# A change to a kernel

A Trainium2 kernel in Tile for eight cores. Each change is traced through the code before it is run; then its result is given, and at the end why.

## The inputs

From the reference program:

~~~python
kernel_name = 'mk_prb_d1_jaxref_r4_b561d4'
_drawn_inputs = setup_float32
def setup_float32(seed: int=0):
    np.random.seed(seed)
    _w = jnp.asarray
    def _L0_attn_setup():
        import jax, jax.numpy as jnp
        import numpy as np
        D_MODEL = 512
        NUM_HEADS = 16
        DK = D_MODEL // NUM_HEADS
        key = jax.random.key(0)
        kx, kq, kk, kv, ko = jax.random.split(key, 5)
        s = 1.0 / np.sqrt(D_MODEL)
        return {'x': jax.random.normal(kx, (4, 512, D_MODEL), dtype=jnp.float32), 'Wq': jax.random.normal(kq, (D_MODEL, D_MODEL), dtype=jnp.float32) * s, 'Wk': jax.random.normal(kk, (D_MODEL, D_MODEL), dtype=jnp.float32) * s, 'Wv': jax.random.normal(kv, (D_MODEL, D_MODEL), dtype=jnp.float32) * s, 'Wo': jax.random.normal(ko, (D_MODEL, D_MODEL), dtype=jnp.float32) * s}
    _L0_attn_in = _L0_attn_setup()
    def _L0_ffn_setup():
        import jax, jax.numpy as jnp
        import numpy as np
        B, S, H, I = (1, 64, 512, 1536)
        def _quantized_matmul(x, w, scale):
            wq = w.astype(jnp.float8_e4m3fn).astype(x.dtype)
            y = jnp.einsum('bsi,io->bso', x, wq)
            return y * scale
        key = jax.random.key(0)
        ks = jax.random.split(key, 7)
        return {'x': jax.random.normal(ks[0], (B, S, H), dtype=jnp.float32), 'gate_w': jax.random.normal(ks[1], (H, I), dtype=jnp.float32) * 0.02, 'up_w': jax.random.normal(ks[2], (H, I), dtype=jnp.float32) * 0.02, 'down_w': jax.random.normal(ks[3], (I, H), dtype=jnp.float32) * 0.02, 'gate_scale': jax.random.uniform(ks[4], (I,), dtype=jnp.float32, minval=0.5, maxval=1.5), 'up_scale': jax.random.uniform(ks[5], (I,), dtype=jnp.float32, minval=0.5, maxval=1.5), 'down_scale': jax.random.uniform(ks[6], (H,), dtype=jnp.float32, minval=0.5, maxval=1.5)}
    _L0_ffn_in = _L0_ffn_setup()
    _d = {'L0_attn_x': _L0_attn_in['x'], 'L0_attn_Wq': _L0_attn_in['Wq'], 'L0_attn_Wk': _L0_attn_in['Wk'], 'L0_attn_Wv': _L0_attn_in['Wv'], 'L0_attn_Wo': _L0_attn_in['Wo'], 'L0_ffn_gate_w': _L0_ffn_in['gate_w'], 'L0_ffn_up_w': _L0_ffn_in['up_w'], 'L0_ffn_down_w': _L0_ffn_in['down_w'], 'L0_ffn_gate_scale': _L0_ffn_in['gate_scale'], 'L0_ffn_up_scale': _L0_ffn_in['up_scale'], 'L0_ffn_down_scale': _L0_ffn_in['down_scale']}
    _x0 = _d['L0_attn_x']
    _d['L0_attn_x'] = jax.random.normal(jax.random.fold_in(jax.random.key(0), 1), (4, 1024, 512), dtype=_x0.dtype)
    del _x0
    return _d
def setup_float32(seed=0):
    import zlib
    import numpy as np
    out = dict(_drawn_inputs(seed))
    spreads = {}
    factors = {}
    for name, (base, spread) in spreads.items():
        noise = np.random.default_rng([zlib.crc32(name.encode()), seed]).standard_normal(out[name].shape)
        drawn = base * np.exp(spread * noise) if base else spread * noise
        out[name] = jnp.asarray(drawn.astype(out[name].dtype))
    for name, factor in factors.items():
        out[name] = (out[name] * factor).astype(out[name].dtype)
    return out
def setup_inputs():
    return {k: jnp.asarray(v).astype(jnp.bfloat16) for k, v in setup_float32(0).items()}
~~~

## The kernel

This version passes the check below.

~~~python
from concourse import mybir
import concourse.bass as bass
from concourse.masks import make_identity
BF = mybir.dt.bfloat16
F32 = mybir.dt.float32
I16 = mybir.dt.int16
ALU = mybir.AluOpType
ACT = mybir.ActivationFunctionType
GROUPS = [list(range(8))]
def input_shard_spec():
    return {
        "L0_attn_x": (("core_a", "core_b"), None, None),
        "L0_attn_Wq": ("hbm", None),
        "L0_attn_Wk": ("hbm", None),
        "L0_attn_Wv": ("hbm", None),
        "L0_ffn_gate_w": (("core_a", "core_b"), "hbm"),
        "L0_ffn_up_w": (("core_a", "core_b"), "hbm"),
        "L0_ffn_down_w": (("core_a", "core_b"), "hbm"),
        "L0_ffn_gate_scale": ("hbm",),
        "L0_ffn_up_scale": ("hbm",),
        "L0_ffn_down_scale": ("hbm",),
    }
ROUNDS = {
    0: [[(0, 0, 0, 512)], [(1, 128, 0, 384), (3, 384, 384, 128)], [(2, 256, 0, 256)]],
    1: [[(0, 0, 0, 512)], [(1, 0, 0, 512)], [(2, 0, 0, 512)], [(3, 0, 0, 512)], [(4, 0, 0, 512)],
        [(5, 128, 0, 384), (7, 384, 384, 128)], [(6, 256, 0, 256)]],
}
def kernel(tc, ins, outs):
    nc = tc.nc
    x = ins["L0_attn_x"]
    out = outs[0]
    pid = nc.partition_id()
    h = pid % 2
    peer = (pid + 1 - 2 * h).with_bounds(min_val=0, max_val=7)
    import contextlib
    with contextlib.ExitStack() as st:
        sb = st.enter_context(tc.tile_pool(name="sb", bufs=1))
        work = st.enter_context(tc.tile_pool(name="work", bufs=3))
        ppool = st.enter_context(tc.tile_pool(name="pp", bufs=7))
        ps = st.enter_context(tc.tile_pool(name="ps", bufs=3, space=bass.MemoryType.PSUM))
        pss = st.enter_context(tc.tile_pool(name="pss", bufs=1, space=bass.MemoryType.PSUM))
        psa = st.enter_context(tc.tile_pool(name="psa", bufs=1, space=bass.MemoryType.PSUM))
        early_st = contextlib.ExitStack()
        early = early_st.enter_context(tc.tile_pool(name="early", bufs=1))
        x_sb = sb.tile([128, 8, 512], BF, name="x_sb")
        for i in range(4):
            nc.sync.dma_start(out=x_sb[:, 2 * i:2 * i + 2, :],
                              in_=x[0, 256 * i:256 * i + 256, :].rearrange("(t p) d -> p t d", p=128))
        wnat = {}
        for n in ("Wq", "Wk", "Wv"):
            wnat[n] = early.tile([128, 2, 512], BF, name=n + "n")
            nc.scalar.dma_start(out=wnat[n][:], in_=ins["L0_attn_" + n][:, :].rearrange("(t p) d -> p t d", p=128))
        gl = early.tile([128, 768], BF, name="gl")
        ul = early.tile([128, 768], BF, name="ul")
        dl = early.tile([128, 3, 256], BF, name="dl")
        nc.gpsimd.dma_start(out=gl[:], in_=ins["L0_ffn_gate_w"][:, :])
        nc.gpsimd.dma_start(out=ul[:], in_=ins["L0_ffn_up_w"][:, :])
        nc.gpsimd.dma_start(out=dl[:], in_=ins["L0_ffn_down_w"][:, :].rearrange("(a p) d -> p a d", p=128))
        gsb = early.tile([128, 768], BF, name="gsb")
        usb = early.tile([128, 768], BF, name="usb")
        dsb = early.tile([128, 256], BF, name="dsb")
        nc.sync.dma_start(out=gsb[:], in_=ins["L0_ffn_gate_scale"][:].partition_broadcast(128))
        nc.sync.dma_start(out=usb[:], in_=ins["L0_ffn_up_scale"][:].partition_broadcast(128))
        nc.sync.dma_start(out=dsb[:], in_=ins["L0_ffn_down_scale"][:].partition_broadcast(128))
        won = early.tile([128, 4, 2, 256], BF, name="won")
        wo_v = ins["L0_attn_Wo"][:, :].rearrange("(t p) d -> p t d", p=128)
        nc.sync.dma_start(out=won[:, :, 0, :], in_=wo_v[:, :, bass.ds(h * 256, 256)])
        nc.sync.dma_start(out=won[:, :, 1, :], in_=wo_v[:, :, bass.ds((1 - h) * 256, 256)])
        ident = sb.tile([128, 128], BF, name="ident")
        make_identity(nc, ident[:])
        mhalf = sb.tile([128, 1], F32, name="mhalf")
        nc.gpsimd.memset(mhalf[:], -0.5)
        gq = sb.tile([128, 768], BF, name="gq")
        uq = sb.tile([128, 768], BF, name="uq")
        dq = sb.tile([128, 3, 256], BF, name="dq")
        gw = sb.tile([128, 8, 768], BF, name="gw")
        uw = sb.tile([128, 8, 768], BF, name="uw")
        dw = sb.tile([128, 8, 768], BF, name="dw")
        snd = [sb.tile([128, 256], BF, name=f"snd{j}") for j in range(4)]
        rcv = [sb.tile([128, 8, 256], BF, name=f"rcv{j}") for j in range(4)]
        osb = [sb.tile([128, 512], BF, name=f"osb{j}") for j in range(4)]
        og = [sb.tile([128, 8, 512], BF, name=f"og{j}") for j in range(4)]
        shared = [t[:] for t in (gw, uw, dw, *rcv, *og)]
        cc = st.enter_context(tc.collective(replica_groups=GROUPS, shared_outs=shared, sems=11))
        def bcast(dst, src, k):
            inc = cc.remote_dma_broadcast_einops(dst, src, remote_sem=cc.sems[k], repeat="R p f -> S p R f")
            cc.wait_inc(cc.sems[k], 16, acquire=[dst])
        ei = [0]
        def evac(dst, src):
            ei[0] += 1
            if ei[0] % 2:
                nc.vector.tensor_copy(dst, src)
            else:
                nc.scalar.copy(dst, src)
        wT = {}
        def transpose_w(n):
            wT[n] = sb.tile([128, 4, 256], BF, name=n + "T")
            for o in range(2):
                p = ps.tile([128, 4, 128], BF, name="tp", tag="ps")
                for k in range(4):
                    nc.tensor.transpose(p[:, k, :], wnat[n][:, o, 128 * k:128 * k + 128], ident[:])
                evac(wT[n][:, :, 128 * o:128 * o + 128], p[:])
        xnT = sb.tile([128, 4, 1024], BF, name="xnT")
        xown = sb.tile([128, 4, 4, 128], BF, name="xown")
        def ln(t):
            s6 = work.tile([128, 6], F32, name="s6")
            nc.vector.bn_stats(s6[:], x_sb[:, t, :])
            mv = work.tile([128, 2], F32, name="mv")
            nc.vector.bn_aggr(mv[:], s6[:])
            ve = work.tile([128, 1], F32, name="ve")
            nc.vector.tensor_scalar(ve[:], mv[:, 1:2], 1e-5, None, op0=ALU.add)
            rs = work.tile([128, 1], F32, name="rs")
            nc.gpsimd.tensor_tensor(rs[:], ve[:], mhalf[:], op=ALU.pow)
            xn = work.tile([128, 512], BF, name="xn")
            nc.vector.tensor_scalar(xn[:], x_sb[:, t, :], mv[:, 0:1], rs[:], op0=ALU.subtract, op1=ALU.mult)
            p = ps.tile([128, 4, 128], BF, name="tp", tag="ps")
            for k in range(4):
                nc.tensor.transpose(p[:, k, :], xn[:, 128 * k:128 * k + 128], ident[:])
            evac(xnT[:, :, 128 * t:128 * t + 128], p[:])
        QT = [sb.tile([128, 1024], BF, name=f"QT{g}") for g in range(2)]
        KT = [sb.tile([128, 1024], BF, name=f"KT{g}") for g in range(2)]
        V = sb.tile([128, 8, 8, 33], BF, name="V")
        nc.gpsimd.memset(V[:, :, :, 32:33], 1.0)
        def qk(n, dst, g, c):
            p = ps.tile([128, 512], F32, name="mm", tag="ps")
            for k in range(4):
                nc.tensor.matmul(p[:], lhsT=wT[n][:, k, 128 * g:128 * g + 128], rhs=xnT[:, k, 512 * c:512 * c + 512],
                                 start=(k == 0), stop=(k == 3))
            evac(dst[g][:, 512 * c:512 * c + 512], p[:])
        def vproj(t):
            p = ps.tile([128, 256], F32, name="mmv", tag="ps")
            for k in range(4):
                nc.tensor.matmul(p[:], lhsT=xnT[:, k, 128 * t:128 * t + 128], rhs=wT["Wv"][:, k, :],
                                 start=(k == 0), stop=(k == 3))
            evac(V[:, t, :, 0:32], p[:].rearrange("p (h d) -> p h d", h=8))
        MAGIC = float(1.5 * 2.0 ** 20)
        def quant(dst, src, scale, nm):
            e = early.tile([128, 768], I16, name="qe")
            nc.vector.tensor_scalar(e[:], src.bitcast(I16), 0x7F80, None, op0=ALU.bitwise_and)
            e2 = early.tile([128, 768], BF, name="qe2")
            nc.vector.tensor_scalar(e2[:], e[:].bitcast(BF), 2.0 ** -6, MAGIC, op0=ALU.max, op1=ALU.mult)
            t = early.tile([128, 768], F32, name="qt")
            nc.vector.tensor_tensor(t[:], src, e2[:], op=ALU.add)
            r = early.tile([128, 768], BF, name="qr")
            nc.vector.tensor_tensor(r[:], t[:], e2[:], op=ALU.subtract)
            rv = r[:].rearrange("p (a c) -> p a c", a=3) if nm == "d" else r[:]
            nc.vector.tensor_tensor(dst, rv, scale, op=ALU.mult)
        Pt = {}
        def scores(g, c):
            for ri, rnd in enumerate(ROUNDS[c]):
                s = pss.tile([128, 4, 512], F32, name="sc")
                for (kt, qo, po, w) in rnd:
                    for hh in range(4):
                        r = slice(32 * hh, 32 * hh + 32)
                        nc.tensor.matmul(s[:, hh, po:po + w], lhsT=KT[g][r, 128 * kt:128 * kt + 128],
                                         rhs=QT[g][r, 512 * c + qo:512 * c + qo + w], start=True, stop=True)
                wt = sum(z[3] for z in rnd)
                pt = ppool.tile([128, 4, 512], BF, name="pt")
                nc.scalar.activation(out=pt[:, :, 0:wt], in_=s[:, :, 0:wt], func=ACT.Exp, scale=float(32 ** -0.5))
                for (kt, qo, po, w) in rnd:
                    if kt >= 4 * c:
                        nc.gpsimd.affine_select(out=pt[:, :, po:po + 128], in_=pt[:, :, po:po + 128],
                                                pattern=[[0, 4], [1, 128]], compare_op=ALU.is_ge, fill=0.0,
                                                base=0, channel_multiplier=-1)
                    Pt[g, c, kt] = (pt, po - qo)
        an = {}
        def av(g, t):
            c = t // 4
            p = psa.tile([128, 4, 33], F32, name="av")
            for hh in range(4):
                for kt in range(t + 1):
                    pt, d = Pt[g, c, kt]
                    q0 = 128 * (t - 4 * c) + d
                    nc.tensor.matmul(p[:, hh, :], lhsT=pt[:, hh, q0:q0 + 128], rhs=V[:, kt, 4 * g + hh, :],
                                     start=(kt == 0), stop=(kt == t))
            rc = work.tile([128, 4, 1], F32, name="rc")
            nc.vector.reciprocal(rc[:], p[:, :, 32:33])
            a = work.tile([128, 4, 32], BF, name="an", bufs=12)
            an[g, t] = a
            nc.vector.tensor_tensor(a[:], p[:, :, 0:32], rc[:].to_broadcast([128, 4, 32]), op=ALU.mult)
        keep = {}
        ratt = {}
        def exchange(j):
            p = ps.tile([128, 2, 2, 128], BF, name="tpa", tag="ps")
            for b in range(2):
                for g in range(2):
                    nc.tensor.transpose(p[:, b, g, :], an[g, 2 * j + b][:].rearrange("p h d -> p (h d)"), ident[:])
            pv = p[:].rearrange("p b g q -> p b (g q)")
            keep[j] = late.tile([128, 256], BF, name=f"keep{j}")
            nc.vector.tensor_copy(snd[j][:].unsqueeze(1), pv[:, bass.ds(1 - h, 1), :])
            nc.vector.tensor_copy(keep[j][:].unsqueeze(1), pv[:, bass.ds(h, 1), :])
            bcast(rcv[j][:], snd[j][:], 3 + j)
            ratt[j] = late.tile([128, 256], BF, name=f"ratt{j}")
            nc.vector.tensor_copy(ratt[j][:].unsqueeze(1), rcv[j][:, bass.ds(peer, 1), :])
        hT = []
        gwv = gw[:].rearrange("p (k s) c -> p k s c", k=4)
        uwv = uw[:].rearrange("p (k s) c -> p k s c", k=4)
        dwv = dw[:].rearrange("p (r s) (a c) -> p r a s c", r=4, a=3)
        xo = xown[:].rearrange("p k j t -> p k (j t)")
        def ffn_h(m):
            hf, cc0 = m // 6, (m % 6) * 128
            pg = ps.tile([128, 512], F32, name="mmg", tag="ps")
            for k in range(4):
                nc.tensor.matmul(pg[:], lhsT=gwv[:, k, hf, cc0:cc0 + 128], rhs=xo[:, k, :], start=(k == 0), stop=(k == 3))
            pu = ps.tile([128, 512], F32, name="mmu", tag="ps")
            for k in range(4):
                nc.tensor.matmul(pu[:], lhsT=uwv[:, k, hf, cc0:cc0 + 128], rhs=xo[:, k, :], start=(k == 0), stop=(k == 3))
            th = work.tile([128, 512], F32, name="th", bufs=2)
            nc.scalar.activation(out=th[:], in_=pg[:], func=ACT.Tanh, scale=0.5)
            sg = work.tile([128, 512], F32, name="sg", bufs=2)
            nc.vector.scalar_tensor_tensor(sg[:], th[:], 1.0, pg[:], op0=ALU.add, op1=ALU.mult)
            nc.vector.scalar_tensor_tensor(hT[m][:], sg[:], 0.5, pu[:], op0=ALU.mult, op1=ALU.mult)
        def final(j):
            p = ps.tile([128, 512], F32, name="mmo", tag="ps")
            for m in range(12):
                nc.tensor.matmul(p[:].rearrange("p (s c) -> p s c", s=2), lhsT=hT[m][:, 128 * j:128 * j + 128],
                                 rhs=dwv[:, m // 3, m % 3, :, :], start=(m == 0), stop=False)
            for k in range(4):
                src = keep[j] if k < 2 else ratt[j]
                nc.tensor.matmul(p[:], lhsT=src[:, 128 * (k % 2):128 * (k % 2) + 128], rhs=WoT[:, k, :],
                                 start=False, stop=(k == 3))
            nc.vector.tensor_tensor(osb[j][:].unsqueeze(1), p[:].unsqueeze(1), x_sb[:, bass.ds(2 * j + h, 1), :], op=ALU.add)
            bcast(og[j][:], osb[j][:], 7 + j)
            ov = out[:, 256 * j:256 * j + 256, :].rearrange("b (s p) d -> p b s d", p=128)
            for q in range(2):
                nc.sync.dma_start(out=ov[:, :, q, :], in_=og[j][:].rearrange("p (b s) d -> p b s d", s=2)[:, :, q, :])
        transpose_w("Wq")
        transpose_w("Wk")
        for t in range(4):
            ln(t)
        for g in range(2):
            qk("Wq", QT, g, 0)
            qk("Wk", KT, g, 0)
        transpose_w("Wv")
        scores(0, 0)
        quant(gq[:], gl[:], gsb[:], "g")
        bcast(gw[:], gq[:], 0)
        quant(uq[:], ul[:], usb[:], "u")
        bcast(uw[:], uq[:], 1)
        for t in range(4):
            vproj(t)
        for t in range(4, 8):
            ln(t)
        scores(1, 0)
        for t in range(4):
            av(0, t)
        dlf = dl[:].rearrange("p a c -> p (a c)")
        quant(dq[:], dlf, dsb[:].unsqueeze(1).to_broadcast([128, 3, 256]), "d")
        bcast(dw[:], dq[:].rearrange("p a c -> p (a c)"), 2)
        for k in range(4):
            nc.vector.tensor_copy(xown[:, k].unsqueeze(2),
                                  xnT[:, k, :].rearrange("p (j s t) -> p j s t", j=4, s=2)[:, :, bass.ds(h, 1), :])
        WoT = sb.tile([128, 4, 512], BF, name="WoT")
        for o in range(4):
            p = ps.tile([128, 4, 128], BF, name="tp", tag="ps")
            wn = won[:, o].rearrange("p s c -> p (s c)")
            for k in range(4):
                nc.tensor.transpose(p[:, k, :], wn[:, 128 * k:128 * k + 128], ident[:])
            evac(WoT[:, :, 128 * o:128 * o + 128], p[:])
        early_st.close()
        late = st.enter_context(tc.tile_pool(name="late", bufs=1, reuse_waits="tile"))
        hT.extend(late.tile([128, 512], BF, name=f"hT{m}") for m in range(12))
        for g in range(2):
            qk("Wq", QT, g, 1)
            qk("Wk", KT, g, 1)
        for t in range(4, 8):
            vproj(t)
        for t in range(4):
            av(1, t)
        exchange(0)
        exchange(1)
        scores(0, 1)
        for m in range(0, 6):
            ffn_h(m)
        for t in range(4, 8):
            av(0, t)
        scores(1, 1)
        for m in range(6, 12):
            ffn_h(m)
        for t in range(4, 8):
            av(1, t)
        exchange(2)
        exchange(3)
        final(0)
        final(1)
        final(2)
        final(3)
~~~

## The check

Each version is built for the chip and then run in the instruction-level simulator with its race detector on. The run must end, and the outputs must be finite and agree with the reference within bounds. A version can fail by a data race, a semaphore race, a deadlock, NaN or inf, wrong values, a read of memory that it has not written, or a refusal by the build. The simulator fills memory that was never written with NaN and refuses most reads of bytes that still belong to an earlier tile. Tile gives a tile its slot at its first write; tiles of one tag take their slots in the order in which the code first writes them, while other ready work may be reordered; a deadlock over slots is found when the kernel is built.

## Change 1, to the kernel above

~~~diff
--- before.py
+++ after.py
@@ -1,6 +1,8 @@
+import contextlib
 from concourse import mybir
 import concourse.bass as bass
 from concourse.masks import make_identity
+from concourse.libnrt import PhysicalAddress, get_dma_mask_from_physical, logical_to_physical_core_id
 BF = mybir.dt.bfloat16
 F32 = mybir.dt.float32
 I16 = mybir.dt.int16
@@ -25,51 +27,70 @@
     1: [[(0, 0, 0, 512)], [(1, 0, 0, 512)], [(2, 0, 0, 512)], [(3, 0, 0, 512)], [(4, 0, 0, 512)],
         [(5, 128, 0, 384), (7, 384, 384, 128)], [(6, 256, 0, 256)]],
 }
+def phys_of(arm, r):
+    return logical_to_physical_core_id(arm.logical - arm.logical % 8 + r, arm.node_id_4, trn_type="TRN2")
+def route(arm, src, dst):
+    return get_dma_mask_from_physical(phys_of(arm, src), phys_of(arm, dst))
+def ones_in(mask):
+    return bin(mask).count("1")
 def kernel(tc, ins, outs):
+    with tc.manual_schedule(engines=None):
+        kernel_body(tc, ins, outs)
+def kernel_body(tc, ins, outs):
     nc = tc.nc
     x = ins["L0_attn_x"]
     out = outs[0]
-    pid = nc.partition_id()
-    h = pid % 2
-    peer = (pid + 1 - 2 * h).with_bounds(min_val=0, max_val=7)
-    import contextlib
     with contextlib.ExitStack() as st:
         sb = st.enter_context(tc.tile_pool(name="sb", bufs=1))
         work = st.enter_context(tc.tile_pool(name="work", bufs=3))
-        ppool = st.enter_context(tc.tile_pool(name="pp", bufs=7))
+        ppool = st.enter_context(tc.tile_pool(name="pp", bufs=10))
         ps = st.enter_context(tc.tile_pool(name="ps", bufs=3, space=bass.MemoryType.PSUM))
         pss = st.enter_context(tc.tile_pool(name="pss", bufs=1, space=bass.MemoryType.PSUM))
         psa = st.enter_context(tc.tile_pool(name="psa", bufs=1, space=bass.MemoryType.PSUM))
         early_st = contextlib.ExitStack()
         early = early_st.enter_context(tc.tile_pool(name="early", bufs=1))
         x_sb = sb.tile([128, 8, 512], BF, name="x_sb")
-        for i in range(4):
-            nc.sync.dma_start(out=x_sb[:, 2 * i:2 * i + 2, :],
-                              in_=x[0, 256 * i:256 * i + 256, :].rearrange("(t p) d -> p t d", p=128))
-        wnat = {}
-        for n in ("Wq", "Wk", "Wv"):
-            wnat[n] = early.tile([128, 2, 512], BF, name=n + "n")
-            nc.scalar.dma_start(out=wnat[n][:], in_=ins["L0_attn_" + n][:, :].rearrange("(t p) d -> p t d", p=128))
+        wnat = {n: early.tile([128, 2, 512], BF, name=n + "n") for n in ("Wq", "Wk", "Wv")}
+        def loadx(eng, t, n):
+            eng.dma_start(out=x_sb[:, t:t + n, :],
+                          in_=x[0, 128 * t:128 * (t + n), :].rearrange("(t p) d -> p t d", p=128))
+        def loadw(eng, n):
+            eng.dma_start(out=wnat[n][:], in_=ins["L0_attn_" + n][:, :].rearrange("(t p) d -> p t d", p=128))
+        loadx(nc.sync, 0, 1)
+        loadw(nc.scalar, "Wq")
+        loadx(nc.sync, 1, 1)
+        loadw(nc.scalar, "Wk")
+        loadx(nc.sync, 2, 1)
+        loadx(nc.sync, 3, 1)
         gl = early.tile([128, 768], BF, name="gl")
         ul = early.tile([128, 768], BF, name="ul")
         dl = early.tile([128, 3, 256], BF, name="dl")
-        nc.gpsimd.dma_start(out=gl[:], in_=ins["L0_ffn_gate_w"][:, :])
-        nc.gpsimd.dma_start(out=ul[:], in_=ins["L0_ffn_up_w"][:, :])
-        nc.gpsimd.dma_start(out=dl[:], in_=ins["L0_ffn_down_w"][:, :].rearrange("(a p) d -> p a d", p=128))
         gsb = early.tile([128, 768], BF, name="gsb")
         usb = early.tile([128, 768], BF, name="usb")
         dsb = early.tile([128, 256], BF, name="dsb")
-        nc.sync.dma_start(out=gsb[:], in_=ins["L0_ffn_gate_scale"][:].partition_broadcast(128))
-        nc.sync.dma_start(out=usb[:], in_=ins["L0_ffn_up_scale"][:].partition_broadcast(128))
-        nc.sync.dma_start(out=dsb[:], in_=ins["L0_ffn_down_scale"][:].partition_broadcast(128))
         won = early.tile([128, 4, 2, 256], BF, name="won")
         wo_v = ins["L0_attn_Wo"][:, :].rearrange("(t p) d -> p t d", p=128)
-        nc.sync.dma_start(out=won[:, :, 0, :], in_=wo_v[:, :, bass.ds(h * 256, 256)])
-        nc.sync.dma_start(out=won[:, :, 1, :], in_=wo_v[:, :, bass.ds((1 - h) * 256, 256)])
+        nc.sync.dma_start(out=gl[:], in_=ins["L0_ffn_gate_w"][:, :])
+        nc.sync.dma_start(out=gsb[:], in_=ins["L0_ffn_gate_scale"][:].partition_broadcast(128))
+        loadx(nc.sync, 4, 2)
+        loadw(nc.sync, "Wv")
+        nc.sync.dma_start(out=ul[:], in_=ins["L0_ffn_up_w"][:, :])
+        nc.sync.dma_start(out=usb[:], in_=ins["L0_ffn_up_scale"][:].partition_broadcast(128))
+        loadx(nc.sync, 6, 2)
+        nc.sync.dma_start(out=dl[:], in_=ins["L0_ffn_down_w"][:, :].rearrange("(a p) d -> p a d", p=128))
+        nc.sync.dma_start(out=dsb[:], in_=ins["L0_ffn_down_scale"][:].partition_broadcast(128))
         ident = sb.tile([128, 128], BF, name="ident")
         make_identity(nc, ident[:])
         mhalf = sb.tile([128, 1], F32, name="mhalf")
         nc.gpsimd.memset(mhalf[:], -0.5)
+        warm = sb.tile([128, 1], F32, name="warm")
+        nc.scalar.activation(out=warm[:], in_=mhalf[:], func=ACT.Exp)
+        V = sb.tile([128, 8, 8, 33], BF, name="V")
+        nc.gpsimd.memset(V[:, :, :, 32:33], 1.0)
+        pid = nc.partition_id()
+        h = pid % 2
+        nc.sync.dma_start(out=won[:, :, 0, :], in_=wo_v[:, :, bass.ds(h * 256, 256)])
+        nc.sync.dma_start(out=won[:, :, 1, :], in_=wo_v[:, :, bass.ds((1 - h) * 256, 256)])
         gq = sb.tile([128, 768], BF, name="gq")
         uq = sb.tile([128, 768], BF, name="uq")
         dq = sb.tile([128, 3, 256], BF, name="dq")
@@ -77,62 +98,66 @@
         uw = sb.tile([128, 8, 768], BF, name="uw")
         dw = sb.tile([128, 8, 768], BF, name="dw")
         snd = [sb.tile([128, 256], BF, name=f"snd{j}") for j in range(4)]
-        rcv = [sb.tile([128, 8, 256], BF, name=f"rcv{j}") for j in range(4)]
+        rcv = [sb.tile([128, 256], BF, name=f"rcv{j}") for j in range(4)]
         osb = [sb.tile([128, 512], BF, name=f"osb{j}") for j in range(4)]
         og = [sb.tile([128, 8, 512], BF, name=f"og{j}") for j in range(4)]
         shared = [t[:] for t in (gw, uw, dw, *rcv, *og)]
         cc = st.enter_context(tc.collective(replica_groups=GROUPS, shared_outs=shared, sems=11))
         def bcast(dst, src, k):
-            inc = cc.remote_dma_broadcast_einops(dst, src, remote_sem=cc.sems[k], repeat="R p f -> S p R f")
+            cc.remote_dma_broadcast_einops(dst, src, remote_sem=cc.sems[k], repeat="R p f -> S p R f")
             cc.wait_inc(cc.sems[k], 16, acquire=[dst])
-        ei = [0]
-        def evac(dst, src):
-            ei[0] += 1
-            if ei[0] % 2:
+        def send(arm, dst_ap, src_ap, k, dst):
+            me = arm.logical % 8
+            pa = PhysicalAddress.from_phys(phys_of(arm, dst))
+            cc.remote_dma(dst_ap, src_ap, remote_sem=cc.sems[k], pid=pa.pnc, routing_id=pa.rid,
+                          dma_engine_mask=route(arm, me, dst))
+        def evac(dst, src, eng):
+            if eng == "v":
                 nc.vector.tensor_copy(dst, src)
             else:
                 nc.scalar.copy(dst, src)
-        wT = {}
-        def transpose_w(n):
-            wT[n] = sb.tile([128, 4, 256], BF, name=n + "T")
-            for o in range(2):
-                p = ps.tile([128, 4, 128], BF, name="tp", tag="ps")
-                for k in range(4):
-                    nc.tensor.transpose(p[:, k, :], wnat[n][:, o, 128 * k:128 * k + 128], ident[:])
-                evac(wT[n][:, :, 128 * o:128 * o + 128], p[:])
+        wT = {n: sb.tile([128, 4, 256], BF, name=n + "T") for n in wnat}
+        WoT = sb.tile([128, 4, 512], BF, name="WoT")
+        def transpose4(dst, src, eng):
+            p = ps.tile([128, 4, 128], BF, name="tp", tag="ps")
+            for k in range(4):
+                nc.tensor.transpose(p[:, k, :], src[:, 128 * k:128 * k + 128], ident[:])
+            evac(dst, p[:], eng)
+        def transpose_w(n, o, eng):
+            transpose4(wT[n][:, :, 128 * o:128 * o + 128], wnat[n][:, o, :], eng)
+        def transpose_wo(o, eng):
+            transpose4(WoT[:, :, 128 * o:128 * o + 128], won[:, o].rearrange("p s c -> p (s c)"), eng)
         xnT = sb.tile([128, 4, 1024], BF, name="xnT")
         xown = sb.tile([128, 4, 4, 128], BF, name="xown")
-        def ln(t):
+        mvs, rss, xns = {}, {}, {}
+        def ln_stats(t):
             s6 = work.tile([128, 6], F32, name="s6")
             nc.vector.bn_stats(s6[:], x_sb[:, t, :])
-            mv = work.tile([128, 2], F32, name="mv")
+            mv = mvs[t] = work.tile([128, 2], F32, name="mv", bufs=4)
             nc.vector.bn_aggr(mv[:], s6[:])
             ve = work.tile([128, 1], F32, name="ve")
             nc.vector.tensor_scalar(ve[:], mv[:, 1:2], 1e-5, None, op0=ALU.add)
-            rs = work.tile([128, 1], F32, name="rs")
+            rs = rss[t] = work.tile([128, 1], F32, name="rs", bufs=4)
             nc.gpsimd.tensor_tensor(rs[:], ve[:], mhalf[:], op=ALU.pow)
-            xn = work.tile([128, 512], BF, name="xn")
-            nc.vector.tensor_scalar(xn[:], x_sb[:, t, :], mv[:, 0:1], rs[:], op0=ALU.subtract, op1=ALU.mult)
-            p = ps.tile([128, 4, 128], BF, name="tp", tag="ps")
-            for k in range(4):
-                nc.tensor.transpose(p[:, k, :], xn[:, 128 * k:128 * k + 128], ident[:])
-            evac(xnT[:, :, 128 * t:128 * t + 128], p[:])
+        def ln_norm(t):
+            xns[t] = work.tile([128, 512], BF, name="xn", bufs=4)
+            nc.vector.tensor_scalar(xns[t][:], x_sb[:, t, :], mvs[t][:, 0:1], rss[t][:], op0=ALU.subtract, op1=ALU.mult)
+        def ln_t(t, eng):
+            transpose4(xnT[:, :, 128 * t:128 * t + 128], xns[t][:], eng)
         QT = [sb.tile([128, 1024], BF, name=f"QT{g}") for g in range(2)]
         KT = [sb.tile([128, 1024], BF, name=f"KT{g}") for g in range(2)]
-        V = sb.tile([128, 8, 8, 33], BF, name="V")
-        nc.gpsimd.memset(V[:, :, :, 32:33], 1.0)
-        def qk(n, dst, g, c):
+        def qk(n, dst, g, lo, w, eng):
             p = ps.tile([128, 512], F32, name="mm", tag="ps")
             for k in range(4):
-                nc.tensor.matmul(p[:], lhsT=wT[n][:, k, 128 * g:128 * g + 128], rhs=xnT[:, k, 512 * c:512 * c + 512],
+                nc.tensor.matmul(p[:, 0:w], lhsT=wT[n][:, k, 128 * g:128 * g + 128], rhs=xnT[:, k, lo:lo + w],
                                  start=(k == 0), stop=(k == 3))
-            evac(dst[g][:, 512 * c:512 * c + 512], p[:])
-        def vproj(t):
+            evac(dst[g][:, lo:lo + w], p[:, 0:w], eng)
+        def vproj(t, eng):
             p = ps.tile([128, 256], F32, name="mmv", tag="ps")
             for k in range(4):
                 nc.tensor.matmul(p[:], lhsT=xnT[:, k, 128 * t:128 * t + 128], rhs=wT["Wv"][:, k, :],
                                  start=(k == 0), stop=(k == 3))
-            evac(V[:, t, :, 0:32], p[:].rearrange("p (h d) -> p h d", h=8))
+            evac(V[:, t, :, 0:32], p[:].rearrange("p (h d) -> p h d", h=8), eng)
         MAGIC = float(1.5 * 2.0 ** 20)
         def quant(dst, src, scale, nm):
             e = early.tile([128, 768], I16, name="qe")
@@ -146,24 +171,25 @@
             rv = r[:].rearrange("p (a c) -> p a c", a=3) if nm == "d" else r[:]
             nc.vector.tensor_tensor(dst, rv, scale, op=ALU.mult)
         Pt = {}
-        def scores(g, c):
-            for ri, rnd in enumerate(ROUNDS[c]):
-                s = pss.tile([128, 4, 512], F32, name="sc")
-                for (kt, qo, po, w) in rnd:
-                    for hh in range(4):
-                        r = slice(32 * hh, 32 * hh + 32)
-                        nc.tensor.matmul(s[:, hh, po:po + w], lhsT=KT[g][r, 128 * kt:128 * kt + 128],
-                                         rhs=QT[g][r, 512 * c + qo:512 * c + qo + w], start=True, stop=True)
-                wt = sum(z[3] for z in rnd)
-                pt = ppool.tile([128, 4, 512], BF, name="pt")
-                nc.scalar.activation(out=pt[:, :, 0:wt], in_=s[:, :, 0:wt], func=ACT.Exp, scale=float(32 ** -0.5))
-                for (kt, qo, po, w) in rnd:
-                    if kt >= 4 * c:
-                        nc.gpsimd.affine_select(out=pt[:, :, po:po + 128], in_=pt[:, :, po:po + 128],
-                                                pattern=[[0, 4], [1, 128]], compare_op=ALU.is_ge, fill=0.0,
-                                                base=0, channel_multiplier=-1)
-                    Pt[g, c, kt] = (pt, po - qo)
-        an = {}
+        def score_round(g, c, ri):
+            rnd = ROUNDS[c][ri]
+            s = pss.tile([128, 4, 512], F32, name="sc")
+            for (kt, qo, po, w) in rnd:
+                for hh in range(4):
+                    r = slice(32 * hh, 32 * hh + 32)
+                    nc.tensor.matmul(s[:, hh, po:po + w], lhsT=KT[g][r, 128 * kt:128 * kt + 128],
+                                     rhs=QT[g][r, 512 * c + qo:512 * c + qo + w], start=True, stop=True)
+            wt = sum(z[3] for z in rnd)
+            pt = ppool.tile([128, 4, 512], BF, name="pt")
+            nc.scalar.activation(out=pt[:, :, 0:wt], in_=s[:, :, 0:wt], func=ACT.Exp, scale=float(32 ** -0.5))
+            for (kt, qo, po, w) in rnd:
+                if kt >= 4 * c:
+                    nc.gpsimd.affine_select(out=pt[:, :, po:po + 128], in_=pt[:, :, po:po + 128],
+                                            pattern=[[0, 4], [1, 128]], compare_op=ALU.is_ge, fill=0.0,
+                                            base=0, channel_multiplier=-1)
+                Pt[g, c, kt] = (pt, po - qo)
+        RC = sb.tile([128, 2, 8, 4, 1], F32, name="RC")
+        an = sb.tile([128, 8, 2, 4, 32], BF, name="an")
         def av(g, t):
             c = t // 4
             p = psa.tile([128, 4, 33], F32, name="av")
@@ -173,115 +199,205 @@
                     q0 = 128 * (t - 4 * c) + d
                     nc.tensor.matmul(p[:, hh, :], lhsT=pt[:, hh, q0:q0 + 128], rhs=V[:, kt, 4 * g + hh, :],
                                      start=(kt == 0), stop=(kt == t))
-            rc = work.tile([128, 4, 1], F32, name="rc")
-            nc.vector.reciprocal(rc[:], p[:, :, 32:33])
-            a = work.tile([128, 4, 32], BF, name="an", bufs=12)
-            an[g, t] = a
-            nc.vector.tensor_tensor(a[:], p[:, :, 0:32], rc[:].to_broadcast([128, 4, 32]), op=ALU.mult)
+            nc.vector.reciprocal(RC[:, g, t], p[:, :, 32:33])
+            nc.vector.tensor_tensor(an[:, t, g], p[:, :, 0:32], RC[:, g, t].to_broadcast([128, 4, 32]), op=ALU.mult)
         keep = {}
-        ratt = {}
         def exchange(j):
             p = ps.tile([128, 2, 2, 128], BF, name="tpa", tag="ps")
             for b in range(2):
                 for g in range(2):
-                    nc.tensor.transpose(p[:, b, g, :], an[g, 2 * j + b][:].rearrange("p h d -> p (h d)"), ident[:])
+                    nc.tensor.transpose(p[:, b, g, :], an[:, 2 * j + b, g].rearrange("p h d -> p (h d)"), ident[:])
             pv = p[:].rearrange("p b g q -> p b (g q)")
             keep[j] = late.tile([128, 256], BF, name=f"keep{j}")
             nc.vector.tensor_copy(snd[j][:].unsqueeze(1), pv[:, bass.ds(1 - h, 1), :])
             nc.vector.tensor_copy(keep[j][:].unsqueeze(1), pv[:, bass.ds(h, 1), :])
-            bcast(rcv[j][:], snd[j][:], 3 + j)
-            ratt[j] = late.tile([128, 256], BF, name=f"ratt{j}")
-            nc.vector.tensor_copy(ratt[j][:].unsqueeze(1), rcv[j][:, bass.ds(peer, 1), :])
-        hT = []
+        def exchange_send(js):
+            for arm in tc.SwitchCoreId([mybir.EngineType.Pool], n=256):
+                me = arm.logical % 8
+                for j in js:
+                    send(arm, rcv[j][:], snd[j][:], 3 + j, me ^ 1)
+                for j in js:
+                    cc.wait_inc(cc.sems[3 + j], ones_in(route(arm, me ^ 1, me)), acquire=[rcv[j][:]])
         gwv = gw[:].rearrange("p (k s) c -> p k s c", k=4)
         uwv = uw[:].rearrange("p (k s) c -> p k s c", k=4)
         dwv = dw[:].rearrange("p (r s) (a c) -> p r a s c", r=4, a=3)
         xo = xown[:].rearrange("p k j t -> p k (j t)")
-        def ffn_h(m):
+        hT = []
+        pgs = {}
+        def take_own(k):
+            nc.vector.tensor_copy(xown[:, k].unsqueeze(2),
+                                  xnT[:, k, :].rearrange("p (j s t) -> p j s t", j=4, s=2)[:, :, bass.ds(h, 1), :])
+        def ffn_gate(m):
             hf, cc0 = m // 6, (m % 6) * 128
-            pg = ps.tile([128, 512], F32, name="mmg", tag="ps")
+            pgs[m] = pg = ps.tile([128, 512], F32, name="mmg", tag="ps")
             for k in range(4):
                 nc.tensor.matmul(pg[:], lhsT=gwv[:, k, hf, cc0:cc0 + 128], rhs=xo[:, k, :], start=(k == 0), stop=(k == 3))
-            pu = ps.tile([128, 512], F32, name="mmu", tag="ps")
-            for k in range(4):
-                nc.tensor.matmul(pu[:], lhsT=uwv[:, k, hf, cc0:cc0 + 128], rhs=xo[:, k, :], start=(k == 0), stop=(k == 3))
             th = work.tile([128, 512], F32, name="th", bufs=2)
             nc.scalar.activation(out=th[:], in_=pg[:], func=ACT.Tanh, scale=0.5)
-            sg = work.tile([128, 512], F32, name="sg", bufs=2)
+            sg = pgs[m] = work.tile([128, 512], F32, name="sg", bufs=2)
             nc.vector.scalar_tensor_tensor(sg[:], th[:], 1.0, pg[:], op0=ALU.add, op1=ALU.mult)
-            nc.vector.scalar_tensor_tensor(hT[m][:], sg[:], 0.5, pu[:], op0=ALU.mult, op1=ALU.mult)
+        def ffn_up(m):
+            hf, cc0 = m // 6, (m % 6) * 128
+            pu = ps.tile([128, 512], F32, name="mmu", tag="ps")
+            for k in range(4):
+                nc.tensor.matmul(pu[:], lhsT=uwv[:, k, hf, cc0:cc0 + 128], rhs=xo[:, k, :], start=(k == 0), stop=(k == 3))
+            nc.vector.scalar_tensor_tensor(hT[m][:], pgs[m][:], 0.5, pu[:], op0=ALU.mult, op1=ALU.mult)
         def final(j):
             p = ps.tile([128, 512], F32, name="mmo", tag="ps")
             for m in range(12):
                 nc.tensor.matmul(p[:].rearrange("p (s c) -> p s c", s=2), lhsT=hT[m][:, 128 * j:128 * j + 128],
                                  rhs=dwv[:, m // 3, m % 3, :, :], start=(m == 0), stop=False)
             for k in range(4):
-                src = keep[j] if k < 2 else ratt[j]
+                src = keep[j] if k < 2 else rcv[j]
                 nc.tensor.matmul(p[:], lhsT=src[:, 128 * (k % 2):128 * (k % 2) + 128], rhs=WoT[:, k, :],
                                  start=False, stop=(k == 3))
             nc.vector.tensor_tensor(osb[j][:].unsqueeze(1), p[:].unsqueeze(1), x_sb[:, bass.ds(2 * j + h, 1), :], op=ALU.add)
-            bcast(og[j][:], osb[j][:], 7 + j)
             ov = out[:, 256 * j:256 * j + 256, :].rearrange("b (s p) d -> p b s d", p=128)
-            for q in range(2):
-                nc.sync.dma_start(out=ov[:, :, q, :], in_=og[j][:].rearrange("p (b s) d -> p b s d", s=2)[:, :, q, :])
-        transpose_w("Wq")
-        transpose_w("Wk")
+            ogv = og[j][:].rearrange("p (b s) d -> p b s d", s=2)
+            for arm in tc.SwitchCoreId([mybir.EngineType.Pool, mybir.EngineType.SP], n=256):
+                me = arm.logical % 8
+                send(arm, og[j][:, me, :], osb[j][:], 7 + j, 0)
+                if me == 0:
+                    cc.wait_inc(cc.sems[7 + j], sum(ones_in(route(arm, r, 0)) for r in range(8)), acquire=[og[j][:]])
+                    for q in range(2):
+                        nc.sync.dma_start(out=ov[:, :, q, :], in_=ogv[:, :, q, :])
+        transpose_w("Wq", 0, "s")
+        transpose_w("Wk", 0, "s")
+        ln_stats(0)
+        ln_stats(1)
+        ln_norm(0)
+        ln_t(0, "s")
+        ln_stats(2)
+        ln_norm(1)
+        ln_t(1, "s")
+        qk("Wq", QT, 0, 0, 256, "s")
+        qk("Wk", KT, 0, 0, 256, "s")
+        ln_stats(3)
+        ln_norm(2)
+        ln_t(2, "s")
+        transpose_w("Wq", 1, "s")
+        ln_norm(3)
+        ln_t(3, "v")
+        qk("Wq", QT, 0, 256, 256, "v")
+        score_order = [(g, c, r) for c in range(2) for g in range(2) for r in range(len(ROUNDS[c]))]
+        clock = {"pe": 10.0, "act": 10.0, "dve": 10.0}
+        done = {}
+        class Unit:
+            def __init__(self, fn, pe, act=0.0, dve=0.0, needs=(), name=None, after=0.0, soft=None):
+                self.soft = soft
+                self.fn, self.pe, self.act, self.dve, self.needs, self.name, self.after = fn, pe, act, dve, needs, name, after
+            def ready_at(self):
+                if any(n not in done for n in self.needs) or (self.soft and self.soft not in done):
+                    return 1e9
+                return max([self.after] + [done[n] for n in self.needs])
+            def emit(self):
+                self.fn()
+                c = clock
+                c["pe"] = max(c["pe"], min(self.ready_at(), 1e8) if self.pe else c["pe"]) + self.pe
+                end = c["pe"]
+                if self.act:
+                    c["act"] = end = max(c["act"], end + 0.1) + self.act
+                if self.dve:
+                    c["dve"] = end = max(c["dve"], end + 0.1 if self.pe else 0) + self.dve
+                if self.name:
+                    done[self.name] = end + 0.15
+        U = Unit
+        for k in [("q", 0, 0), ("k", 0, 0)]:
+            done[k] = 0.0
+        qk("Wk", KT, 0, 256, 256, "s")
+        fillers = [
+            U(lambda: quant(gq[:], gl[:], gsb[:], "g"), 0, 0, 2.75, name="gq"),
+            U(lambda: bcast(gw[:], gq[:], 0), 0, needs=["gq"]),
+            U(lambda: transpose_w("Wk", 1, "s"), 0.27, 0.5, name="wk1"),
+            U(lambda: qk("Wq", QT, 1, 0, 512, "s"), 1.05, 0.6, name=("q", 1, 0)),
+            U(lambda: qk("Wk", KT, 1, 0, 512, "s"), 1.05, 0.6, needs=["wk1"], name=("k", 1, 0)),
+            U(lambda: quant(uq[:], ul[:], usb[:], "u"), 0, 0, 2.75, name="uq"),
+            U(lambda: bcast(uw[:], uq[:], 1), 0, needs=["uq"]),
+            U(lambda: transpose_w("Wv", 0, "s"), 0.27, 0.5, name="wv0"),
+            U(lambda: transpose_w("Wv", 1, "s"), 0.27, 0.5, name="wv1"),
+            U(lambda: (ln_stats(4), ln_stats(5), ln_norm(4)), 0, 0, 2.0, name="n4"),
+        ]
         for t in range(4):
-            ln(t)
+            fillers.append(U(lambda t=t: vproj(t, "v"), 0.54, 0, 0.35, needs=["wv1"], name=("v", t)))
+        fillers += [
+            U(lambda: (ln_stats(6), ln_norm(5)), 0, 0, 1.1, name="n5"),
+            U(lambda: ln_t(4, "s"), 0.27, 0.5, needs=["n4"], name="x4"),
+            U(lambda: (ln_stats(7), ln_norm(6)), 0, 0, 1.1, name="n6"),
+            U(lambda: ln_t(5, "s"), 0.27, 0.5, needs=["n5"], name="x5"),
+            U(lambda: ln_norm(7), 0, 0, 0.4, name="n7"),
+            U(lambda: ln_t(6, "s"), 0.27, 0.5, needs=["n6"], name="x6"),
+            U(lambda: ln_t(7, "s"), 0.27, 0.5, needs=["n7"], name="x7"),
+        ]
         for g in range(2):
-            qk("Wq", QT, g, 0)
-            qk("Wk", KT, g, 0)
-        transpose_w("Wv")
-        scores(0, 0)
-        quant(gq[:], gl[:], gsb[:], "g")
-        bcast(gw[:], gq[:], 0)
-        quant(uq[:], ul[:], usb[:], "u")
-        bcast(uw[:], uq[:], 1)
-        for t in range(4):
-            vproj(t)
+            fillers.append(U(lambda g=g: qk("Wq", QT, g, 512, 512, "v"), 1.05, 0, 0.6, needs=["x7"], name=("q", g, 1)))
+            fillers.append(U(lambda g=g: qk("Wk", KT, g, 512, 512, "v"), 1.05, 0, 0.6, needs=["x7"], name=("k", g, 1)))
+            if g == 0:
+                for k in range(4):
+                    fillers.append(U(lambda k=k: take_own(k), 0, 0, 0.35, needs=["x7"], name=("xo", k)))
         for t in range(4, 8):
-            ln(t)
-        scores(1, 0)
-        for t in range(4):
-            av(0, t)
-        dlf = dl[:].rearrange("p a c -> p (a c)")
-        quant(dq[:], dlf, dsb[:].unsqueeze(1).to_broadcast([128, 3, 256]), "d")
-        bcast(dw[:], dq[:].rearrange("p a c -> p (a c)"), 2)
-        for k in range(4):
-            nc.vector.tensor_copy(xown[:, k].unsqueeze(2),
-                                  xnT[:, k, :].rearrange("p (j s t) -> p j s t", j=4, s=2)[:, :, bass.ds(h, 1), :])
-        WoT = sb.tile([128, 4, 512], BF, name="WoT")
+            fillers.append(U(lambda t=t: vproj(t, "v"), 0.54, 0, 0.35, needs=["x7"], name=("v", t)))
+        fillers.append(U(lambda: quant(dq[:], dl[:].rearrange("p a c -> p (a c)"),
+                                       dsb[:].unsqueeze(1).to_broadcast([128, 3, 256]), "d"), 0, 0, 2.75,
+                         needs=[("k", 0, 1)], name="dq"))
+        fillers.append(U(lambda: bcast(dw[:], dq[:].rearrange("p a c -> p (a c)"), 2), 0, needs=["dq"]))
         for o in range(4):
-            p = ps.tile([128, 4, 128], BF, name="tp", tag="ps")
-            wn = won[:, o].rearrange("p s c -> p (s c)")
-            for k in range(4):
-                nc.tensor.transpose(p[:, k, :], wn[:, 128 * k:128 * k + 128], ident[:])
-            evac(WoT[:, :, 128 * o:128 * o + 128], p[:])
-        early_st.close()
-        late = st.enter_context(tc.tile_pool(name="late", bufs=1, reuse_waits="tile"))
-        hT.extend(late.tile([128, 512], BF, name=f"hT{m}") for m in range(12))
-        for g in range(2):
-            qk("Wq", QT, g, 1)
-            qk("Wk", KT, g, 1)
-        for t in range(4, 8):
-            vproj(t)
-        for t in range(4):
-            av(1, t)
-        exchange(0)
-        exchange(1)
-        scores(0, 1)
-        for m in range(0, 6):
-            ffn_h(m)
-        for t in range(4, 8):
-            av(0, t)
-        scores(1, 1)
-        for m in range(6, 12):
-            ffn_h(m)
-        for t in range(4, 8):
-            av(1, t)
-        exchange(2)
-        exchange(3)
-        final(0)
-        final(1)
-        final(2)
-        final(3)
+            fillers.append(U(lambda o=o: transpose_wo(o, "v"), 0.27, 0, 0.35, name=("wo", o)))
+        def open_late():
+            nonlocal late
+            early_st.close()
+            late = st.enter_context(tc.tile_pool(name="late", bufs=1, reuse_waits="tile"))
+            hT.extend(late.tile([128, 512], BF, name=f"hT{m}") for m in range(12))
+        late = None
+        fillers.append(U(open_late, 0, needs=["dq"] + [("wo", o) for o in range(4)], name="late"))
+        for m in range(12):
+            fillers.append(U(lambda m=m: ffn_gate(m), 1.05, 0.6, 0.6, needs=["late", ("xo", 3)], after=24.0, name=("fg", m)))
+            fillers.append(U(lambda m=m: ffn_up(m), 1.05, 0, 0.6, needs=["late", ("xo", 3)], after=24.0, soft=("fg", m)))
+        avs = []
+        for c in range(2):
+            for g in range(2):
+                last = (g, c, len(ROUNDS[c]) - 1)
+                for t in range(4 * c, 4 * c + 4):
+                    need = [("p", g, c, kt) for kt in range(t + 1)] + [("v", kt) for kt in range(t + 1)]
+                    avs.append(U(lambda g=g, t=t: av(g, t), 0.1 * (t + 1) + 0.05, 0, 0.35, needs=need))
+        def pop_filler():
+            for L in (avs, fillers):
+                for u in L:
+                    if u.pe == 0 and u.ready_at() < 1e9:
+                        L.remove(u)
+                        return u
+                    if u.ready_at() <= clock["pe"]:
+                        L.remove(u)
+                        return u
+            best = min(avs + fillers, key=lambda u: u.ready_at(), default=None)
+            if best is not None and best.ready_at() < 1e9:
+                (avs if best in avs else fillers).remove(best)
+                return best
+            return None
+        exp_end = 0.0
+        for (g, c, r) in score_order:
+            need = [("q", g, c), ("k", g, c)]
+            while True:
+                ready = all(n in done for n in need) and clock["pe"] >= max([exp_end] + [done[n] for n in need]) - 0.3
+                if ready:
+                    break
+                u = pop_filler()
+                if u is None:
+                    break
+                u.emit()
+            w = sum(z[3] for z in ROUNDS[c][r])
+            score_round(g, c, r)
+            clock["pe"] = max(clock["pe"], exp_end + 0.1) + 0.2 + w / 512 * 0.27
+            clock["act"] = exp_end = max(clock["act"], clock["pe"] + 0.1) + 0.2 + w / 512 * 1.55
+            for z in ROUNDS[c][r]:
+                done["p", g, c, z[0]] = exp_end + 0.9
+        while True:
+            u = pop_filler()
+            if u is None:
+                break
+            u.emit()
+        assert not fillers and not avs
+        for j in range(4):
+            exchange(j)
+        exchange_send([0, 1, 2, 3])
+        for j in range(4):
+            final(j)
~~~

### Trace

1. Hunks in order.
- Imports and `phys_of`, `route`, `ones_in`: helpers for physical core ids and DMA engine masks.
- `kernel` wraps the body in `tc.manual_schedule(engines=None)`; `peer` goes; `pp` grows from 7 to 10 slots.
- Loads are split and reordered; gate, up and down weights move from the gpsimd queue to sync; `warm` is added; `V`'s ones column and `pid`/`h` move.
- `rcv[j]` shrinks to [128,256]; `send` is new; `evac` takes an engine; transposes become `transpose4`.
- `ln` splits into `ln_stats`, `ln_norm`, `ln_t`; `mv`, `rs`, `xn` get 4 slots.
- `qk` takes a column range; `scores` becomes `score_round`; `RC` and `an` become whole tiles in `sb`.
- `exchange` loses its broadcast; `exchange_send` uses sems 3..6 between pairs; `ratt` goes.
- `ffn_h` splits in two; `final` sends `osb` to core 0 on sems 7..10, and only core 0 stores.
- A Python list scheduler decides the emission order.

2. SBUF, in bytes per partition. `sb`: x_sb 8192, ident 256, mhalf and warm 64, V 4224, gq/uq/dq 4608, gw/uw/dw 36864, snd 2048, rcv 2048, osb 4096, og 32768, wT 6144, WoT 4096, xnT 8192, xown 4096, QT/KT 8192, RC 256, an 4096: 130240. `pp` 10 x 4096 = 40960. `work`: small tiles 448, xn 4096, th 4096, sg 4096 = 12736. `early`: wnat 6144, gl/ul/dl 4608, scales 3584, won 4096, quant scratch 7680 = 26112; `late` needs only 14336. The sum is 210048. The Trainium skill gives about 208 KiB usable, so about 2,800 remain. Against the passing code the difference is about +256 (pp +12288, rcv -14336, an +1024 net, xn +1024, small tiles +256). It fits.

3. PSUM: `ps` 3 banks, `sc` [4,512] F32 4 banks, `av` 1 bank: 8, unchanged. Each `ps` tile is evacuated by the function that opens it. `pgs[m]` is rebound from `pg` to the SBUF tile `sg`, so no gate bank is held while `ffn_up` runs.

4. Prologue reads. `qk("Wq", QT, 0, 0, 256)` reads wT columns 0:128, written by `transpose_w(...,0)`, and xnT 0:256, written by `ln_t(0)` and `ln_t(1)`. Columns 256:512 follow `ln_t(2)` and `ln_t(3)`. Is `done[("k",0,0)] = 0.0` premature? `qk("Wk", KT, 0, 256, 256, "s")` is called directly, before the score loop. K for g=1 needs Wk half 1: `needs=["wk1"]`. Q half 1 was transposed in the prologue. All writers come first.

5. Does the unordered `n7` read a missing `mvs[7]`? `ln_norm(7)` has no needs and zero `pe`. `pop_filler` walks in list order, and n4, n5, n6 also have zero pe and no needs, so each is taken before n7; n6 calls `ln_stats(7)`. With four `xn` slots, norm 4 replaces xn 0, read by `ln_t(0)` in the prologue; norms 5..7 replace 1..3, also read. `mv` and `rs` follow the same rotation.

6. FFN units: can `ffn_up(m)` precede its gate, or a third `sg` precede the first's reader? `soft=("fg", m)` gives 1e9 until the gate is emitted. Once fg0 is removed, up0 stands before fg1 with the same `after`, so the order is fg0, up0, fg1, up1. Two `sg` slots suffice. `open_late` waits for dq and all wo; gq, uq and the Wv transposes are taken earlier. The gw and uw broadcasts are emitted before `late`.

7. The pt slots are the serious question. There are 3+3+7+7 = 20 tiles on 10 slots; under program order a tile whose predecessor's reader is emitted after the next score round would close a cycle through `sc`. Running the clock: tile 1, (0,0,0), is emitted at pe 10.0; exp_end 12.32. Then gq, gw broadcast, wk1, q(1,0), uq, uw broadcast, wv0; tile 2 comes at pe 12.06, exp_end 15.67. Then wv1, k(1,0), n4..n7, wo0..wo3 (no needs), v0 at 16.32; tile 3, exp_end about 18.27. v1, v2, tile 4, v3, x4..x7, tile 5 at about 20.5, exp_end 24.35. Next the four take_own units.

8. Continuing: v0..v3 are done at 22.0, 22.35, 22.7, 23.05 because dve lags. av(0,0) to av(0,3) are therefore popped at about 22.0 to 23.5, before tile 6. Tiles 1..3 have their last readers emitted. q(0,1) follows, tile 6, then av(1,0), k(0,1), dq, `late`, and av(1,1..3) as p(1,0,*) reach 25.25 and 26.86. `avs` is searched before `fillers`, so all are emitted in the first c=1 rounds. Tiles 11..13 reuse 1..3; tiles 14..16 reuse 4..6: covered.

9. Tile 17, (1,1,3), reuses tile 7, last read by av(0,7). That needs v7 (dve time around 34) and p(0,1,6), which is exp_end of tile 13 plus 0.9. Tiles 14, 15, 16 take about 1.75 each on the model's ACT clock, while a score advances pe by 0.47. Each wait therefore pops work of about a microsecond or more. One filler may run before av(0,6) and av(0,7) become ready, yet the waits for tiles 15 and 16, and again 17, take `avs` first. Both are emitted before tile 17. Tiles 18..20 reuse 8..10, released by the same avs. The full emission after 28 was estimated, not listed entry by entry, but the margin is over a round.

10. End of the loop: every `needs` name is produced by some unit or score, so pops drain both lists and the assert holds. `nonlocal late` binds, since `late = None` is in the same function.

11. `av`: `RC[:, g, t]` is [128,4,1], matching `p[:, :, 32:33]`; `an[:, t, g]` is [128,4,32] and flattens to 128 for the transpose. DVE takes one tensor input from PSUM each time. Exchange follows all av.

12. Pair exchange. Each core sends snd[j] to `me ^ 1` on sem 3+j and waits for `ones_in(route(arm, me ^ 1, me))`, the same mask its sender uses. One sender, one wait and one semaphore per j, so no other increment can meet it. The received block is the peer's half, as `ratt` was; `WoT` orders own half then other half as before. All sends precede the waits on Pool, so a pair cannot block each other.

13. Final. Rank r writes `og[j][:, r, :]` on core 0, disjoint slices; core 0 waits for the sum over eight masks on sem 7+j, each used once, with `acquire` before the stores. Core 0's own send is counted (r = 0). On other cores og is never read and out is never stored. Whether the output is taken from core 0 alone is not shown; the source of the check's output is left out. How `remote_dma` turns its mask into increments is likewise left out.

14. Pool order across cores: each broadcast and its wait sit at the same program place on all cores, and the quantised data depends only on earlier work. No core's send stands behind a wait that needs a later send. gq, uq, dq, snd and osb are each written once, so no source is overwritten in flight.

15. Weighing: the riskiest accesses are the reuse of pt slots, closed by the search order `for L in (avs, fillers)` with the clock margin in step 9, and the core-0 gather, closed by the wait over all eight masks. The core-0-only output remains the main doubt. No printed line shows a fault, so the forecast is a pass.

Verdict before the run: it passes the check (chance of passing: 72 in 100).

### Result

The version passed the check.

## Why change 1 passed

A near version deadlocked:

~~~text
concourse.bass_interp.DeadlockException: Deadlock detected!
Tile sg_764 (needed by I-765, InstTensorScalarPtr from kernel.py::238) is waiting for a slot of tag 'sg' (without tag= or offset=, a tile's tag is its name) of pool 'work' (bufs=2); all of that tag's slots are held by sg_739, sg_755.
Tile mmu_799 (needed by I-800, InstMatmult from kernel.py::243) is waiting for a slot of tag 'ps' of pool 'ps' (bufs=3); all of that tag's slots are held by mmg_757, mmu_774, mmu_780.
If the tiles on a line above must be live at the same time, raise bufs= for their tag or give some of them another tag.
[cut]
~~~

From that version to this one:

~~~diff
--- before.py
+++ after.py
@@ -284,8 +284,9 @@
         done = {}
         class Unit:
-            def __init__(self, fn, pe, act=0.0, dve=0.0, needs=(), name=None, after=0.0):
+            def __init__(self, fn, pe, act=0.0, dve=0.0, needs=(), name=None, after=0.0, soft=None):
+                self.soft = soft
                 self.fn, self.pe, self.act, self.dve, self.needs, self.name, self.after = fn, pe, act, dve, needs, name, after
             def ready_at(self):
-                if any(n not in done for n in self.needs):
+                if any(n not in done for n in self.needs) or (self.soft and self.soft not in done):
                     return 1e9
                 return max([self.after] + [done[n] for n in self.needs])
@@ -351,5 +352,5 @@
         for m in range(12):
             fillers.append(U(lambda m=m: ffn_gate(m), 1.05, 0.6, 0.6, needs=["late", ("xo", 3)], after=24.0, name=("fg", m)))
-            fillers.append(U(lambda m=m: ffn_up(m), 1.05, 0, 0.6, needs=["late", ("fg", m)], after=24.0))
+            fillers.append(U(lambda m=m: ffn_up(m), 1.05, 0, 0.6, needs=["late", ("xo", 3)], after=24.0, soft=("fg", m)))
         avs = []
         for c in range(2):
~~~

The place that could most easily have broken is the FFN filler order: `sg` has `bufs=2`, and each `sg` is freed only by the `scalar_tensor_tensor` of its `ffn_up`. If three gates are emitted before the first up, the third `sg` waits for a reader that stands behind it.

The near version did this. It put `("fg", m)` in the up's `needs`, so `ready_at` returned the gate's modelled finish time, later than `clock["pe"]`. `pop_filler` then passed over the up and took the next gate, already ready.

Its message fits: `sg_764` waits while `sg_739` and `sg_755` hold both slots. The three `ps` slots are held by `mmg_757`, likely the third gate's product, and by `mmu_774` and `mmu_780`, likely ups whose DVE instructions come after I-765 in the emitted order.

Here `soft=("fg", m)` only tests `self.soft not in done`; the gate's time is left out of `max([self.after] + ...)`. Gate m, up m and gate m+1 share `needs` and `after`, so list order, and `min` on ties, gives fg0, up0, fg1, up1. The rule comes from the code (`bufs=2` and the emission order) and the message.

The `pt` slots also hold: `avs` is searched first, and av(0,7) is emitted before tile 16, ahead of tile 17, which needs tile 7's slot.

On a chip. No chip run of this version is shown, and a pass in the simulator leaves that open.

The trace in hindsight. The forecast was right. Step 6 decided it: it asked about a third `sg` and closed it with `soft`.

Step 7: "exp_end 24.35" should be 24.44, since x4 to x7 push the ACT clock to 22.69 before tile 5 adds 1.75. Step 8's "25.25" is then 25.34. Step 8: "k(0,1), dq, `late`, and av(1,1..3)" is out of order; by the clock av(1,1) to av(1,3), q(1,1), k(1,1) and v4 to v7 come first, and dq and `late` follow tile 9. Step 8 also puts av(1,0) after tile 6; it is ready at 22.0, so by the clock it is popped at 22.15, right after av(0,0) and before av(0,1) and tile 6.

Step 12: "All sends precede the waits on Pool" is false; by default `cc.wait_inc` executes nothing on Pool.

Step 9 was an estimate; a recount agrees. Step 13 rested on left-out lines; the pass settles, for the checker, that core 0's store suffices and the mask counts match.

To carry over. When a Python cost model orders emission under `tc.manual_schedule`, check for every tag with few `bufs` that each slot's last reader is emitted before the tile that reuses the slot, ties and modelled finish times included.
